# A change to a kernel

A Trainium2 kernel in raw Bass. Each change is traced through the code before it is run; then its result is given, and at the end why.

## The inputs

The reference program's inputs, by name, type and shape:

~~~text
x: float32 [4, 1024, 256]
ctx_768: float32 [4, 64, 192]
L0_xattn_Wq: float32 [256, 256]
L0_xattn_bq: float32 [256]
L0_xattn_Wk: float32 [192, 256]
L0_xattn_bk: float32 [256]
L0_xattn_Wv: float32 [192, 256]
L0_xattn_bv: float32 [256]
L0_xattn_Wo: float32 [256, 256]
L0_xattn_bo: float32 [256]
L0_ffn_gate_w: float32 [8, 256]
L0_ffn_sh_gate: float32 [512, 256]
L0_ffn_sh_up: float32 [512, 256]
L0_ffn_sh_down: float32 [256, 512]
L0_ffn_eg: float32 [8, 512, 256]
L0_ffn_eu: float32 [8, 512, 256]
L0_ffn_ed: float32 [8, 256, 512]
~~~

## The kernel

This version passes the check below. Parts that the changes do not touch are left out, as marked.

~~~python
from contextlib import ExitStack
import concourse.bass as bass
from concourse import mybir
ALU = mybir.AluOpType
ACT = mybir.ActivationFunctionType
AX = mybir.AxisListType
F32 = mybir.dt.float32
F16 = mybir.dt.float16
I32 = mybir.dt.int32
P = 128
RSQRT_LINKS = 12
MAGIC = 1597463007.0
def build(nc, x, ctx_t, wq, bq, wk, bk, wv, bv, wo, bo, gate_t, w_all, out):
    B, N, C = x.shape
    CK, BK = ctx_t.shape
    KV = BK // B
    E = w_all.shape[0] // 3 - 1
    HD = 16
    D = C // HD
    HF = C // P
    HH = HD // HF
    F = w_all.shape[2] // HF
    FC = F // P
    T = B * N
    NT = T // P
    GT = 4
    GC = GT * P
    NG = NT // GT
# ... lines 29 to 46 left out
    RT = 4
    XB = 4
    NBUF = 6
    OW = 2 * D + 2
    RP = P // RT
    x_tiles = x.rearrange("b n c -> (b n) c").rearrange("(t p) c -> p t c", p=P)
    out_tiles = out[0:T, :].rearrange("(t p) c -> p t c", p=P)
    with ExitStack() as ctx:
        def sb(name, shape, dt):
            return ctx.enter_context(nc.sbuf_tensor(name, shape, dt))
        def sem(name):
            return ctx.enter_context(nc.semaphore(name))
        bank = [ctx.enter_context(nc.psum_tensor(f"bank{i}", [P, 512], F32)) for i in range(8)]
        x_sb = sb("x_sb", [P, NT, C], F32)
        qx = sb("qx", [P, 2, HF, T], F16)
# ... lines 62 to 90 left out
        ident = sb("ident", [P, P], F16)
        gate_hl = sb("gate_hl", [P, HF, 2, E], F16)
        gate_f = sb("gate_f", [P, HF, E], F32)
        used = [0]
        def carve(shape, dt, parts=P):
            n = 1
            for s in shape:
                n *= s
            cols = n * (2 if dt in (F32, I32) else 1)
            a = arena[0:parts, used[0]:used[0] + cols]
            used[0] += (cols + 15) // 16 * 16
            assert used[0] <= E * 3 * 2 * 1024
            if dt != F16:
                a = a.bitcast(dt)
            if len(shape) == 1:
                return a
            names = "abcde"[:len(shape)]
            return a.rearrange(f"p ({' '.join(names)}) -> p {' '.join(names)}",
                               **{k: v for k, v in zip(names, shape)})
        loads_from = used[0]
        ctx_a = carve([BK], F32)
        ctx_b = carve([BK], F32, CK - P)
        ctx2_a = carve([B, 2, KV], F32)
        ctx2_b = carve([B, 2, KV], F32, CK - P)
        wk_a = carve([C], F32)
        wk_b = carve([C], F32, CK - P)
        wv_a = carve([C], F32)
        wv_b = carve([C], F32, CK - P)
        wq_f = carve([HF, C], F32)
        wo_f = carve([HF, C], F32)
        loads_to = used[0]
        wq_hl = carve([2, HF, C], F16)
        wo_hl = carve([2, HF, C], F16)
        bq_c = carve([HF], F32)
        bk_c = carve([HF], F32)
        bv_r = carve([C], F32, 1)
        bo_r = carve([C], F32, 1)
        ones_r = carve([P], F32, 1)
        ones_f = carve([P], F32)
        bo_bc = carve([C], F32)
        k_f = carve([HF, BK], F32)
        k_h = carve([HF, BK], F16)
        k_l = carve([HF, BK], F16)
        head_mask = carve([HH], F16)
        k_blk = carve([2, B, HF, HH, KV], F16)
        v_blk_h = carve([B, HD // 2, OW], F16)
        v_blk_l = carve([B, HD // 2, 2 * D], F16)
# ... lines 138 to 158 stand in the diff
        xn = carve([2, GT, C], F32)
# ... lines 160 to 170 stand in the diff
        p_l = carve([2, 4, 512], F16)
        r_sum = carve([UT, HD], F32)
        o_f = carve([2, UT, C], F32)
        o_t = carve([2, UT, 2, HF, P], F16)
        used[0] = loads_from
        o_hl = carve([2, UT, 2, C], F16)
        assert used[0] <= loads_to
        used[0] = shared_from
        x2 = carve([2, GT, C], F32)
        x2_hl = carve([XB, GT, 2, C], F16)
        route = [carve([E * NT], F32) for _ in range(7)]
        pick_et = carve([E, NT], F16)
# ... lines 183 to 186 left out
        used[0] = 12 * 2048
# ... lines 188 to 190 left out
        m1 = sb("m1", [P, NT], F32)
        m2 = sb("m2", [P, NT], F32)
        rk = sb("rk", [P, NT], F32)
        w1 = sb("w1", [P, NT], F32)
        w2 = sb("w2", [P, NT], F32)
# ... lines 196 to 200 left out
        big_end = sb("big_end", [P, E], F32)
        big_e = sb("big_e", [P, E], F32)
        small_e = sb("small_e", [P, E], F32)
        small_end = sb("small_end", [P, E], F32)
        limit_e = sb("limit_e", [P, E], F32)
# ... lines 206 to 211 stand in the diff
        h_h = h_hl[:, :, 0]
        h_l = h_hl[:, :, 1]
        r_a, r_b, pick1, pick2 = [a.rearrange("p (t e) -> p t e", e=E) for a in route[0:4]]
# ... lines 215 to 222 stand in the diff
        bo_ready = sem("bo_ready")
# ... lines 224 to 234 stand in the diff
        xnl_ready = sem("xnl_ready")
        xt_ready = sem("xt_ready")
        xt_copied = sem("xt_copied")
        q_ready = sem("q_ready")
        qf_ready = sem("qf_ready")
        qh_ready = sem("qh_ready")
        ql_ready = sem("ql_ready")
        bo_added = sem("bo_added")
# ... lines 243 to 245 left out
        mt_ready = sem("mt_ready")
        mt_copied = sem("mt_copied")
# ... lines 248 to 300 left out
        sp_y = sem("sp_y")
        sp_w = sem("sp_w")
        sp_w_mul = sem("sp_w_mul")
        wt_ready = sem("wt_ready")
        wt_stored = sem("wt_stored")
# ... lines 306 to 324 stand in the diff
        NK = len(steps)
        first_step = [steps.index((n, 0)) for n in range(NSL)]
        last_step = [first_step[n] + (1 if big[n] else 0) for n in range(NSL)]
        def buffers(n):
            q = rank_of[n] % 2
# ... lines 330 to 344 left out
        def splits_of(k):
            lo, hi = SPLITS.get(k, (0, 0))
            return range(lo, hi)
        def weights_split(eng):
            for r in range(4):
                eng.wait_ge(w_lo[r], (3 * (E + 1) + 3 - r) // 4)
        def known(u, lag):
            return 0 <= u - lag < NU
        def rsqrt(dve, link, var, ve, bit, t, y):
            link(dve.tensor_scalar(ve, var, EPS, None, ALU.add))
            link(dve.tensor_scalar(bit, ve.bitcast(I32), 1, None, ALU.logical_shift_right))
            link(dve.tensor_scalar(y.bitcast(I32), bit, -1.0, MAGIC, ALU.mult, ALU.add))
            for _ in range(3):
                link(dve.scalar_tensor_tensor(out=t, in0=y, scalar=-0.5, in1=y, op0=ALU.mult, op1=ALU.mult))
                link(dve.tensor_tensor(t, t, ve, ALU.mult))
# ... lines 360 to 389 stand in the diff
                sp.dma_start(w_stage[:, q % 4, :], w_all[q]).then_inc(w_loaded[q % 4], 16)
            for q in range(4):
                load_w(q)
            rows_t = rows_d.rearrange("(t p) c -> p t c", p=P)
            for v in range(NU):
                sp.wait_ge(ol_ready, v + 1)
                if v >= 2:
                    sp.wait_ge(y_ready, v - 1)
                for t in range(UT):
                    sp.dma_start_transpose(o_t[:, v % 2, t].rearrange("p s h q -> p (s h) q"),
# ... lines 400 to 403 left out
            def transpose_x2(g):
                sp.wait_ge(x2l_ready, g + 1)
# ... lines 406 to 419 left out
            for q in range(NG + 5, 3 * (E + 1)):
                load_w(q)
                if q == 17:
                    sp.wait_ge(wt_ready, 1)
                    sp.dma_start(rows_t[:, :, C:RW], r_b).then_inc(wt_stored, 16)
            sp.wait_ge(place_ready, 1)
            for n in range(NSL):
                for r in buffers(n):
                    sp.wait_ge(x_got[r], 16 * (uses(n) + 1))
# ... lines 429 to 434 left out
        def _(pool):
# ... lines 436 to 440 left out
            pool.memset(ones_f, 1.0).then_inc(const_ready, 1)
            pool.memset(v_blk_h, 0.0).then_inc(const_ready, 1)
            pool.memset(v_blk_l, 0.0).then_inc(const_ready, 1)
            pool.iota(rank[:, :], pattern=[[-1, E]], base=E, channel_multiplier=0,
                      allow_small_or_imprecise_dtypes=True).then_inc(const_ready, 1)
            pool.memset(tri[:, :], 1.0).then_inc(const_ready, 1)
            pool.memset(ones_h[:, :], 1.0).then_inc(const_ready, 1)
            pool.iota(tile_step[:, :], pattern=[[P, NT + 1]], base=0, channel_multiplier=0,
                      allow_small_or_imprecise_dtypes=True).then_inc(const_ready, 1)
            pool.iota(slot_no[:, 0:NBIG], pattern=[[2, NBIG]], base=0, channel_multiplier=0,
                      allow_small_or_imprecise_dtypes=True).then_inc(const_ready, 1)
            pool.iota(slot_no[:, NBIG:NSL], pattern=[[1, NSM]], base=0, channel_multiplier=0,
                      allow_small_or_imprecise_dtypes=True).then_inc(const_ready, 1)
            pool.iota(lane_iota[:, :], pattern=[[1, P]], base=0, channel_multiplier=0,
                      allow_small_or_imprecise_dtypes=True).then_inc(const_ready, 1)
            pool.iota(slot_iota[:, :], pattern=[[1, NS]], base=0, channel_multiplier=0,
                      allow_small_or_imprecise_dtypes=True).then_inc(const_ready, 1)
            pool.iota(pick_no[:, :], pattern=[[1, PICKS]], base=1, channel_multiplier=0,
                      allow_small_or_imprecise_dtypes=True).then_inc(const_ready, 1)
            pool.iota(lane_no[:, :], pattern=[[0, 1]], base=0, channel_multiplier=1,
                      allow_small_or_imprecise_dtypes=True).then_inc(const_ready, 1)
            pool.iota(dump_row[:, :], pattern=[[0, 1]], base=P + T, channel_multiplier=1,
                      allow_small_or_imprecise_dtypes=True).then_inc(const_ready, 1)
            pool.wait_ge(const_ready, 19)
            pool.affine_select(out=tri[:, :], in_=tri[:, :], compare_op=ALU.is_gt, fill=0.0, base=0,
                               pattern=[[1, P]], channel_multiplier=-1).then_inc(const_ready, 1)
            pool.affine_select(out=ident[:, :], in_=ident[:, :], compare_op=ALU.not_equal, fill=1.0, base=0,
                               pattern=[[-1, P]], channel_multiplier=1).then_inc(const_ready, 1)
            pool.affine_select(out=head_mask, in_=head_mask, compare_op=ALU.is_ge, fill=0.0, base=0,
                               pattern=[[-D, HH]], channel_multiplier=1).then_inc(const_ready, 1)
            pool.wait_ge(const_ready, 22)
            pool.affine_select(out=head_mask, in_=head_mask, compare_op=ALU.is_ge, fill=0.0, base=D - 1,
                               pattern=[[D, HH]], channel_multiplier=-1).then_inc(const_ready, 1)
            for r in range(RT):
                rows = neg_ind[r * RP:(r + 1) * RP]
                pool.wait_ge(const_ready, N_CONST - 6 + r)
                pool.affine_select(out=rows, in_=rows, compare_op=ALU.not_equal, fill=-1.0, base=-2 * r,
                                   pattern=[[-HH, HF], [-1, 2], [0, KV]],
                                   channel_multiplier=1).then_inc(const_ready, 1)
# ... lines 480 to 501 stand in the diff
                        v = u - 2
                        pool.wait_ge(oh_ready, v + 1)
                        if v >= 2:
                            pool.wait_ge(ot_got[v % 2], 16 * UT * (v // 2))
                        pool.tensor_tensor(o_hl[:, v % 2, :, 1], o_f[:, v % 2], o_hl[:, v % 2, :, 0],
                                           ALU.subtract).then_inc(ol_ready, 1)
                    if known(u, 0):
                        k = RT * u + r
# ... lines 510 to 512 left out
                        pool.tensor_tensor(p_l[:, u % 2, r], p_f[:, r], p_h[:, u % 2, r],
                                           ALU.subtract).then_inc(pl_ready, 1)
# ... lines 515 to 523 left out
            def scatter(n):
                pool.wait_ge(sp_y, n + 1)
                if n == 0:
                    pool.wait_ge(out_stored, 16 * (NG + 1))
# ... lines 528 to 530 left out
                for r, i in zip(buffers(n), columns(n)):
                    pool.indirect_dma_start(
                        out=out, out_offset=bass.IndirectOffsetOnAxis(ap=map_i[:, 1, i:i + 1], axis=0),
                        in_=y_sb[:, r], in_offset=None, compute_op=ALU.add).then_inc(y_out[r], 16)
            def store_out(g):
                pool.wait_ge(ffn_added, g + 1)
                pool.dma_start(out_tiles[:, g * GT:(g + 1) * GT, :],
                               x_sb[:, g * GT:(g + 1) * GT, :]).then_inc(out_stored, 16)
            AHEAD = 3
            for q in range(1, 3 * (E + 1), 2):
                w = w_sh[:, q] if q < 3 else w_qs[:, q - 3]
                pool.wait_ge(w_hi, q + 1)
                pool.tensor_tensor(w[:, 1], w_stage[:, q % 4, :], w[:, 0], ALU.subtract).then_inc(w_lo[q % 4], 1)
                if q == 21:
                    for g in range(NGB - 1):
                        store_out(g)
                    pool.dma_start(out[T:T + P, :], x_sb[:, 0, :]).then_inc(out_stored, 16)
                    pool.wait_ge(place_ready, 1)
                    pool.wait_ge(wt_stored, 16)
                    for r in range(XB):
                        pool.wait_ge(x2_stored[r], 16 * (NG // XB))
# ... lines 552 to 554 left out
            for g in range(NGB - 1, NG):
                store_out(g)
            for n in range(NSL):
                if n + AHEAD < NSL:
                    gather(n + AHEAD)
                if n >= 2:
                    scatter(n - 2)
            for n in range(NSL - 2, NSL):
# ... lines 563 to 607 stand in the diff
                act.wait_ge(w_loaded[q % 4], 16 * (q // 4 + 1))
                act.copy(w[:, 0], w_stage[:, q % 4, :]).then_inc(w_hi, 1)
            def exps(u, r):
                k = RT * u + r
# ... lines 612 to 614 left out
                act.activation(p_f[:, r], bank[r][:, :], ACT.Exp, scale=exp_scale).then_inc(exp_ready, 1)
            def cast_p(u, r):
                k = RT * u + r
# ... lines 618 to 620 left out
                act.copy(p_h[:, u % 2, r], p_f[:, r]).then_inc(ph_ready, 1)
            def unit(u):
# ... lines 623 to 627 left out
                if known(u, 2):
# ... lines 629 to 632 left out
                    act.copy(o_hl[:, v % 2, :, 0], o_f[:, v % 2]).then_inc(oh_ready, 1)
# ... lines 634 to 642 left out
            def norm2(g):
                if g >= 2:
                    act.wait_ge(x2l_ready, g - 1)
                for i in range(GT):
                    t = GT * g + i
                    ins = act.activation(x2[:, g % 2, i], x_sb[:, t, :], ACT.Identity,
                                         scale=rstd2[:, t:t + 1], bias=shift2[:, t:t + 1])
# ... lines 650 to 655 left out
            def shared_step(k):
# ... lines 657 to 674 left out
                act.copy(h_h[:, hc % 2], h_f[:, hc % 2]).then_inc(hh_ready, 1)
# ... lines 676 to 680 left out
            def slot_step(k):
# ... lines 682 to 686 left out
                if k >= 1 and not is_big(k - 1):
# ... lines 688 to 691 left out
                    act.copy(ht[:, m % 2], bank[4][:, :].bitcast(F16).rearrange(
                        "p (s f t) -> p s f t", s=2, f=FC)).then_inc(sp_ht_copied, 1)
                if k < NK:
# ... lines 695 to 697 left out
                    act.copy(h_sp[:, k % 3, 0], h_f[:, k % 2]).then_inc(sp_hh, 1)
            for k in range(NK + 1):
                slot_step(k)
        @block.vector
        def _(dve):
            links = [0]
            def link(ins):
# ... lines 705 to 776 stand in the diff
            dve.tensor_scalar(exp_scale, flag[:, 1:2], SCALE, None, ALU.mult).then_inc(scale_ready, 1)
            def clip(u, r):
                if known(u, 0):
                    dve.wait_ge(st_scored, RT * u + r + 1)
                    dve.tensor_scalar(bank[r][:, :], bank[r][:, :], CLIP, -CLIP, ALU.min,
                                      ALU.max).then_inc(st_clipped, 1)
            def normalise(v):
                dve.wait_ge(pv_ready, v + 1)
                for t in range(UT):
                    ins = dve.reciprocal(r_sum[:, t].rearrange("p (j h) -> p j h", h=2),
                                         bank[4 + t][:, 0:HD // 2 * OW].rearrange(
                                             "p (j w) -> p j w", w=OW)[:, :, 2 * D:OW])
# ... lines 789 to 792 left out
                for t in range(UT):
                    ins = dve.tensor_tensor(
# ... lines 795 to 806 left out
            def residual(v):
                dve.wait_ge(y_ready, v + 1)
                if v == 0:
                    dve.wait_ge(bo_added, NG)
                xu = x_sb[:, bass.ts(v, UT), :]
                dve.tensor_tensor(xu, xu, bank[6][:, :].rearrange("p (t c) -> p t c", t=UT),
                                  ALU.add).then_inc(y_added, 1)
# ... lines 814 to 1020 left out
            def add_shared(n):
                dve.wait_ge(down_used, FC * (n + 1))
                for i in range(GT // 2):
                    xt = x_sb[:, GT * n + 2 * i:GT * n + 2 * i + 2, :]
                    ins = dve.tensor_tensor(xt, xt, bank[4 + i][:, :].rearrange("p (t c) -> p t c", t=2), ALU.add)
# ... lines 1026 to 1031 left out
            def lane_weights(n):
# ... lines 1033 to 1037 left out
                dve.tensor_tensor(pick_w[:, r[0]:r[-1] + 1], held,
                                  slot_1h[:, at:at + 1, :].to_broadcast([P, len(r), E]), ALU.mult).then_inc(sp_w_mul, 1)
                dve.wait_ge(sp_w_mul, n + 1)
                dve.tensor_reduce(lane_w[:, r[0]:r[-1] + 1], pick_w[:, r[0]:r[-1] + 1], AX.X,
                                  ALU.add).then_inc(sp_w, 1)
            def slot_step(k):
                if k < NK:
# ... lines 1045 to 1047 left out
                    dve.tensor_tensor(h_f[:, k % 2], bank[2 + k % 2][:, :], act_g[:, k % 2],
                                      ALU.mult).then_inc(sp_h, 1)
                if k >= 2 and last_step[steps[k - 2][0]] == k - 2:
# ... lines 1051 to 1060 left out
                    for t, a in enumerate(r):
                        ins = dve.tensor_scalar(y_sb[:, a], bank[5 + n % 3][:, bass.ts(t, C)],
                                                lane_w[:, a:a + 1], None, ALU.mult)
                    ins.then_inc(sp_y, 1)
                if k < NK:
                    dve.wait_ge(sp_hh, k + 1)
                    dve.tensor_tensor(h_sp[:, k % 3, 1], h_f[:, k % 2], h_sp[:, k % 3, 0],
                                      ALU.subtract).then_inc(sp_hl, 1)
                if k < NK and steps[k][1] == 0:
                    lane_weights(steps[k][0])
            for k in range(NK + 2):
                slot_step(k)
        @block.tensor
# ... lines 1074 to 1147 stand in the diff
                if u > 0:
                    pe.wait_ge(exp_ready, RT * u)
                for hf in range(HF):
                    for i, (a, c) in enumerate(THREE):
                        for r in range(RT):
                            rows = slice(r * RP, (r + 1) * RP)
                            ins = mm(bank[r][:, bass.ts(hf, UC)],
                                     k_blk[rows, a, u // UB, hf, 2 * r:2 * r + 2, :].rearrange("p h k -> p (h k)"),
                                     qx[rows, c, hf, bass.ts(u, UC)], hf == 0 and i == 0, False)
                            if hf == HF - 1 and i == 2:
                                ins.then_inc(st_scored, 1)
            def subtract_max(u, r):
                pe.wait_ge(st_clipped, RT * u + r + 1)
                rows = slice(r * RP, (r + 1) * RP)
                for hf in range(HF):
                    ins = mm(bank[r][:, bass.ts(hf, UC)], neg_ind[rows, hf].rearrange("p a k -> p (a k)"),
                             m_t[rows, bass.ts(u, UC)], False, True)
                ins.then_inc(st_ready, 1)
            def weigh(u):
# ... lines 1167 to 1169 left out
                for r in range(RT):
                    pe.wait_ge(pl_ready, RT * u + r + 1)
# ... lines 1172 to 1221 left out
            def count():
# ... lines 1223 to 1382 left out
~~~

## The check

Each version is built for the chip and then run in the instruction-level simulator with its race detector on. The run must end, and the outputs must be finite and agree with the reference within bounds. A version can fail by a data race, a semaphore race, a deadlock, NaN or inf, wrong values, a read of memory that it has not written, or a refusal by the build. The simulator fills memory that was never written with NaN and refuses most reads of bytes that still belong to an earlier tile.

## Change 1, to the kernel above

~~~diff
--- before.py
+++ after.py
@@ -138,21 +138,16 @@
         neg_ind = carve([HF, 2, KV], F16)
         m_t = carve([T], F16)
         stats = carve([2, GT, 6], F32)
-        mean_var = carve([2, GT, 2], F32)
+        stats1 = carve([NT, 6], F32)
         mv2 = carve([NT, 2], F32)
         ve2 = carve([NT], F32)
         bits2 = carve([NT], I32)
         t2 = carve([NT], F32)
         rstd2 = carve([NT], F32)
         shift2 = carve([NT], F32)
-        var_eps = carve([2, GT], F32)
-        rstd = carve([2, GT], F32)
-        bits = carve([2, GT], I32)
-        newton = carve([2, GT], F32)
         q_sum = carve([NG * HF + HF], F32)
         flag = carve([4], F32)
         exp_scale = carve([1], F32)
-        carrier = carve([1], F32)
         m_raw = carve([2, GT, HD], F32)
         m_cl = carve([2, GT, RT, RP], F16)
         shared_from = used[0]
@@ -160,11 +155,7 @@
         xn_h = carve([2, GT, C], F16)
         xn_l = carve([2, GT, C], F16)
         xn_t = carve([2, 2, HF, GC], F16)
-        q_from = used[0]
         q_f = carve([2, HF, GC], F32)
-        used[0] = q_from
-        v_f = carve([B, C], F32)
-        v_hh = carve([B, C], F16)
         used[0] = shared_from
         p_f = carve([4, 512], F32)
         p_h = carve([2, 4, 512], F16)
@@ -206,6 +197,8 @@
         jump_e = sb("jump_e", [P, E], F32)
         pos_f = sb("pos_f", [P, TOP, NT], F32)
         hidden = sb("hidden", [P, 6 * GC], F32)
+        v_f = hidden[:, 0:B * C].rearrange("p (b c) -> p b c", b=B)
+        v_hh = hidden[:, B * C:B * C + B * C // 2].bitcast(F16).rearrange("p (b c) -> p b c", b=B)
         act_g = hidden[:, 0:2 * GC].rearrange("p (r n) -> p r n", r=2)
         h_f = hidden[:, 2 * GC:4 * GC].rearrange("p (r n) -> p r n", r=2)
         h_hl = hidden[:, 4 * GC:6 * GC].bitcast(F16).rearrange("p (r s n) -> p r s n", r=2, s=2)
@@ -215,8 +208,10 @@
         run_et, pos_et = [a.rearrange("p (e t) -> p e t", e=E) for a in route[4:6]]
         one_et = route[6]
         const_ready = sem("const_ready")
-        kv_loaded = sem("kv_loaded")
-        x_loaded = [sem("x_loaded0"), sem("x_loaded1")]
+        k_loaded = sem("k_loaded")
+        q_loaded = sem("q_loaded")
+        v_loaded = sem("v_loaded")
+        x_loaded = [sem(f"x_loaded{g}") for g in range(NG)]
         w_loaded = [sem(f"w_loaded{i}") for i in range(4)]
         k_ready = sem("k_ready")
         v_ready = sem("v_ready")
@@ -224,11 +219,15 @@
         k_copied = sem("k_copied")
         v_copied = sem("v_copied")
         bo_copied = sem("bo_copied")
+        wq_hi = sem("wq_hi")
+        wq_lo = sem("wq_lo")
         proj_split = sem("proj_split")
+        kh_ready = sem("kh_ready")
+        klo_ready = sem("klo_ready")
+        moments_ready = sem("moments_ready")
         kblk_ready = sem("kblk_ready")
         vblk_ready = sem("vblk_ready")
         dve_link = sem("dve_link")
-        ln1_link = sem("ln1_link")
         ln2_link = sem("ln2_link")
         xn_ready = sem("xn_ready")
         xnh_ready = sem("xnh_ready")
@@ -306,19 +305,13 @@
         block = ctx.enter_context(nc.Block())
         LAST_LAG = 4
         N_CONST = 29
-        N_KV = 17
-        def batches(eng, body):
-            body(0)
-            with eng.Fori(1, B) as b:
-                body(b)
+        N_K, N_Q, N_V = 5, 3, 9
+        AHEAD_XN = 1
+        SCORES_WITH = {2: (0,), 3: (1,), 4: (2,), 5: (3, 4), 6: (5,), 7: (6,), 8: (7,)}
+        DVE_TILES = {n: (GT - 1,) if n >= 3 else () for n in range(NG)}
         def run_units(body):
             for u in range(NU + LAST_LAG):
                 body(u)
-        def apart(eng, sem_, value, settled, count):
-            if not isinstance(value, int):
-                value = eng.to_reg(value)
-            eng.wait_ge(settled, count)
-            eng.wait_ge(sem_, value)
         big = [(n + 1) * NBIG // NSL > n * NBIG // NSL for n in range(NSL)]
         rank_of = [sum(big[:n]) if big[n] else n - sum(big[:n]) for n in range(NSL)]
         steps = [(n, st) for n in range(NSL) for st in range(2 if big[n] else 1)]
@@ -360,30 +353,31 @@
                 link(dve.scalar_tensor_tensor(out=y, in0=t, scalar=1.5, in1=y, op0=ALU.add, op1=ALU.mult))
         @block.sync
         def _(sp):
-            sp.dma_start(ctx_a, ctx_t[0:P, :]).then_inc(kv_loaded, 16)
-            sp.dma_start(ctx_b, ctx_t[P:CK, :]).then_inc(kv_loaded, 16)
-            sp.dma_start(wk_a, wk[0:P, :]).then_inc(kv_loaded, 16)
-            sp.dma_start(wk_b, wk[P:CK, :]).then_inc(kv_loaded, 16)
-            sp.dma_start(bk_c, bk).then_inc(kv_loaded, 16)
-            sp.dma_start(bq_c, bq).then_inc(kv_loaded, 16)
+            def load_x(g):
+                sp.dma_start(x_sb[:, g * GT:(g + 1) * GT, :],
+                             x_tiles[:, g * GT:(g + 1) * GT, :]).then_inc(x_loaded[g], 16)
+            sp.dma_start(ctx_a, ctx_t[0:P, :]).then_inc(k_loaded, 16)
+            sp.dma_start(wk_a, wk[0:P, :]).then_inc(k_loaded, 16)
+            sp.dma_start(ctx_b, ctx_t[P:CK, :]).then_inc(k_loaded, 16)
+            sp.dma_start(wk_b, wk[P:CK, :]).then_inc(k_loaded, 16)
+            load_x(0)
+            sp.dma_start(bk_c, bk).then_inc(k_loaded, 16)
+            sp.dma_start(wq_f, wq.rearrange("(h p) c -> p h c", p=P)).then_inc(q_loaded, 16)
+            load_x(1)
+            sp.dma_start(bq_c, bq).then_inc(q_loaded, 16)
+            sp.dma_start(bo_r, bo.rearrange("(a c) -> a c", a=1)).then_inc(q_loaded, 16)
+            for g in range(2, NG):
+                load_x(g)
             for a in range(2):
                 sp.dma_start(ctx2_a[:, :, a, :], ctx_t[0:P, :].rearrange("p (b k) -> p b k", b=B)
-                             ).then_inc(kv_loaded, 16)
+                             ).then_inc(v_loaded, 16)
                 sp.dma_start(ctx2_b[:, :, a, :], ctx_t[P:CK, :].rearrange("p (b k) -> p b k", b=B)
-                             ).then_inc(kv_loaded, 16)
-            sp.dma_start(x_sb[:, 0:GT, :], x_tiles[:, 0:GT, :]).then_inc(x_loaded[0], 16)
-            sp.dma_start(wq_f, wq.rearrange("(h p) c -> p h c", p=P)).then_inc(kv_loaded, 16)
-            sp.dma_start(wv_a, wv[0:P, :]).then_inc(kv_loaded, 16)
-            sp.dma_start(wv_b, wv[P:CK, :]).then_inc(kv_loaded, 16)
-            sp.dma_start(bv_r, bv.rearrange("(a c) -> a c", a=1)).then_inc(kv_loaded, 16)
-            sp.dma_start(bo_r, bo.rearrange("(a c) -> a c", a=1)).then_inc(kv_loaded, 16)
-            sp.dma_start(wo_f, wo.rearrange("(h p) c -> p h c", p=P)).then_inc(kv_loaded, 16)
-            sp.dma_start(gate_f[:, :, :], gate_t.rearrange("(h p) e -> p h e", p=P)).then_inc(kv_loaded, 16)
-            for g in range(1, NG):
-                if g >= 2:
-                    sp.wait_ge(x_loaded[g % 2], 16 * (g // 2))
-                sp.dma_start(x_sb[:, g * GT:(g + 1) * GT, :],
-                             x_tiles[:, g * GT:(g + 1) * GT, :]).then_inc(x_loaded[g % 2], 16)
+                             ).then_inc(v_loaded, 16)
+            sp.dma_start(wv_a, wv[0:P, :]).then_inc(v_loaded, 16)
+            sp.dma_start(wv_b, wv[P:CK, :]).then_inc(v_loaded, 16)
+            sp.dma_start(bv_r, bv.rearrange("(a c) -> a c", a=1)).then_inc(v_loaded, 16)
+            sp.dma_start(wo_f, wo.rearrange("(h p) c -> p h c", p=P)).then_inc(v_loaded, 16)
+            sp.dma_start(gate_f[:, :, :], gate_t.rearrange("(h p) e -> p h e", p=P)).then_inc(v_loaded, 16)
             def load_w(q):
                 if q >= 4:
                     sp.wait_ge(w_lo[q % 4], q // 4)
@@ -480,22 +474,39 @@
             for h2 in range(2):
                 pool.wait_ge(const_ready, N_CONST - 2 + h2)
                 pool.memset(v_blk_h[h2 * KV:(h2 + 1) * KV, :, :, 2 * D + h2:2 * D + h2 + 1], 1.0).then_inc(const_ready, 1)
+            pool.wait_ge(const_ready, N_CONST)
+            pool.wait_ge(wq_hi, 1)
+            pool.tensor_tensor(wq_hl[:, 1], wq_f, wq_hl[:, 0], ALU.subtract).then_inc(wq_lo, 1)
+            def normal_low(n):
+                pool.wait_ge(xnh_ready, n + 1)
+                if n >= 2:
+                    pool.wait_ge(xt_ready, n - 1)
+                pool.tensor_tensor(xn_l[:, n % 2], xn[:, n % 2], xn_h[:, n % 2], ALU.subtract).then_inc(xnl_ready, 1)
+            def add_bo(n):
+                xg = x_sb[:, bass.ts(n, GT), :]
+                pool.tensor_tensor(xg, xg, bo_bc.unsqueeze(1).to_broadcast([P, GT, C]),
+                                   ALU.add).then_inc(bo_added, 1)
+            def query_low(n):
+                for hf in range(HF):
+                    pool.wait_ge(qh_ready, HF * n + hf + 1)
+                    pool.tensor_tensor(qx[:, 1, hf, bass.ts(n, GC)], q_f[:, n % 2, hf],
+                                       qx[:, 0, hf, bass.ts(n, GC)], ALU.subtract).then_inc(ql_ready, 1)
+            def key_low(b):
+                pool.wait_ge(kh_ready, 2)
+                for hf in range(HF):
+                    pool.tensor_tensor(
+                        k_blk[:, 1, b, hf],
+                        k_l[:, hf, bass.ts(b, KV)].unsqueeze(1).to_broadcast([P, HH, KV]),
+                        head_mask.unsqueeze(2).to_broadcast([P, HH, KV]), ALU.mult).then_inc(klo_ready, 1)
+            normal_low(0)
             pool.wait_ge(bo_copied, 1)
-            def phase1(b):
-                for s in range(2):
-                    n = 2 * b + s
-                    pool.wait_ge(xnh_ready, n + 1)
-                    if not isinstance(b, int):
-                        pool.wait_ge(xt_ready, GT * (n - 1))
-                    pool.tensor_tensor(xn_l[:, s], xn[:, s], xn_h[:, s], ALU.subtract).then_inc(xnl_ready, 1)
-                    xg = x_sb[:, bass.ts(n, GT), :]
-                    pool.tensor_tensor(xg, xg, bo_bc.unsqueeze(1).to_broadcast([P, GT, C]),
-                                       ALU.add).then_inc(bo_added, 1)
-                    for hf in range(HF):
-                        pool.wait_ge(qh_ready, HF * n + hf + 1)
-                        pool.tensor_tensor(qx[:, 1, hf, bass.ts(n, GC)], q_f[:, s, hf],
-                                           qx[:, 0, hf, bass.ts(n, GC)], ALU.subtract).then_inc(ql_ready, 1)
-            batches(pool, phase1)
+            for n in range(NG):
+                if n + 1 < NG:
+                    normal_low(n + 1)
+                add_bo(n)
+                query_low(n)
+                if 1 <= n <= B:
+                    key_low(n - 1)
             def unit(u):
                 for r in range(RT):
                     if r == 2 and known(u, 2):
@@ -563,45 +574,66 @@
                 scatter(n)
         @block.scalar
         def _(act):
+            act.wait_ge(q_loaded, 16 * N_Q)
+            act.copy(wq_hl[:, 0], wq_f).then_inc(wq_hi, 1)
             for hf in range(HF):
                 act.wait_ge(k_ready, hf + 1)
                 act.activation(k_f[:, hf], bank[hf][:, 0:BK], ACT.Identity, bias=bk_c[:, hf:hf + 1],
                                accum_out=q_sum[:, NG * HF + hf:NG * HF + hf + 1]).then_inc(k_copied, 1)
-            for b in range(B):
+            act.wait_ge(bo_ready, 1)
+            act.copy(bo_bc, bank[7][:, 0:C]).then_inc(bo_copied, 1)
+            act.wait_ge(const_ready, N_CONST)
+            def normal(n):
+                act.wait_ge(moments_ready, 1 if n < 2 else 2)
+                if n >= 2:
+                    act.wait_ge(xnl_ready, n - 1)
+                for i in range(GT):
+                    t = GT * n + i
+                    if i not in DVE_TILES[n]:
+                        ins = act.activation(xn[:, n % 2, i], x_sb[:, t, :], ACT.Identity,
+                                             scale=rstd2[:, t:t + 1], bias=shift2[:, t:t + 1])
+                ins.then_inc(xn_ready, 1)
+                act.wait_ge(xn_ready, n + 1 + sum(len(DVE_TILES[m]) > 0 for m in range(n + 1)))
+                if n >= 2:
+                    act.wait_ge(xt_ready, n - 1)
+                act.copy(xn_h[:, n % 2], xn[:, n % 2]).then_inc(xnh_ready, 1)
+            def copy_xt(n):
+                act.wait_ge(xt_ready, n + 1)
+                if n >= 2:
+                    act.wait_ge(q_ready, HF * (n - 1))
+                for a in range(2):
+                    act.copy(xn_t[:, n % 2, :, :, bass.ts(a, 2 * P)].rearrange("p s h (i t) -> p i s h t", i=2),
+                             bank[a][:, :].bitcast(F16).rearrange("p (i s h t) -> p i s h t", i=2, s=2, h=HF)
+                             ).then_inc(xt_copied, 1)
+            def query(n):
+                for hf in range(HF):
+                    act.wait_ge(q_ready, HF * n + hf + 1)
+                    if n >= 2:
+                        act.wait_ge(ql_ready, HF * (n - 2) + hf + 1)
+                    act.activation(q_f[:, n % 2, hf], bank[2 + hf][:, :], ACT.Identity, bias=bq_c[:, hf:hf + 1],
+                                   accum_out=q_sum[:, HF * n + hf:HF * n + hf + 1]).then_inc(qf_ready, 1)
+                for hf in range(HF):
+                    act.wait_ge(qf_ready, HF * n + hf + 1)
+                    act.copy(qx[:, 0, hf, bass.ts(n, GC)], q_f[:, n % 2, hf]).then_inc(qh_ready, 1)
+            def copy_max(n):
+                act.wait_ge(mt_ready, n + 1)
+                act.copy(m_t[:, bass.ts(n, GC)], bank[6][:, bass.ts(n % 2, 256)].bitcast(F16)).then_inc(mt_copied, 1)
+            def copy_v(b):
                 act.wait_ge(v_ready, b + 1)
-                act.copy(v_f[:, b], bank[2 + b][:, 0:C]).then_inc(v_copied, 1)
-            act.wait_ge(bo_ready, 1)
-            act.copy(bo_bc, bank[6][:, 0:C]).then_inc(bo_copied, 1)
-            act.wait_ge(const_ready, N_CONST)
-            def phase1(b):
-                loop = not isinstance(b, int)
-                for s in range(2):
-                    n = 2 * b + s
-                    act.wait_ge(xn_ready, n + 1)
-                    if loop:
-                        act.wait_ge(xt_ready, GT * (n - 1))
-                    act.copy(xn_h[:, s], xn[:, s]).then_inc(xnh_ready, 1)
-                    for i in range(GT):
-                        act.wait_ge(xt_ready, GT * n + i + 1)
-                        if loop and i == 0:
-                            act.wait_ge(q_ready, HF * (n - 1))
-                        act.copy(xn_t[:, s, :, :, bass.ts(i, P)],
-                                 bank[i % 2][:, 0:256].bitcast(F16).rearrange("p (s h t) -> p s h t", s=2, h=HF)
-                                 ).then_inc(xt_copied, 1)
-                    for hf in range(HF):
-                        act.wait_ge(q_ready, HF * n + hf + 1)
-                        if loop:
-                            act.wait_ge(ql_ready, HF * (n - 2) + hf + 1)
-                        act.activation(q_f[:, s, hf], bank[2 + hf][:, :], ACT.Identity, bias=bq_c[:, hf:hf + 1],
-                                       accum_out=q_sum[:, bass.ds(HF * n + hf, 1)]).then_inc(qf_ready, 1)
-                        act.wait_ge(qf_ready, HF * n + hf + 1)
-                        act.copy(qx[:, 0, hf, bass.ts(n, GC)], q_f[:, s, hf]).then_inc(qh_ready, 1)
-                    if loop or s == 1:
-                        act.wait_ge(mt_ready, n)
-                        act.copy(m_t[:, bass.ts(n - 1, GC)], bank[6][:, 0:256].bitcast(F16)).then_inc(mt_copied, 1)
-            batches(act, phase1)
-            act.wait_ge(mt_ready, NG)
-            act.copy(m_t[:, bass.ts(NG - 1, GC)], bank[6][:, 0:256].bitcast(F16)).then_inc(mt_copied, 1)
+                act.copy(v_f[:, b], bank[7][:, 0:C]).then_inc(v_copied, 1)
+            normal(0)
+            for n in range(NG):
+                copy_xt(n)
+                if n + 1 < NG:
+                    normal(n + 1)
+                query(n)
+                if 2 <= n < 2 + B:
+                    copy_v(n - 2)
+                for j in SCORES_WITH.get(n - 1, ()):
+                    if j >= 1:
+                        copy_max(j - 1)
+            for j in range(SCORES_WITH[NG - 1][0], NG):
+                copy_max(j)
             act.wait_ge(scale_ready, 1)
             def split_hi(q):
                 w = w_sh[:, q] if q < 3 else w_qs[:, q - 3]
@@ -705,72 +737,78 @@
                 links[0] += 1
                 ins.then_inc(dve_link, 1)
                 dve.wait_ge(dve_link, links[0])
-            dve.wait_ge(kv_loaded, 16 * N_KV)
-            for w, hl in ((wq_f, wq_hl), (wo_f, wo_hl), (gate_f[:, :, :], gate_hl[:, :, :, :].rearrange("p h s e -> p s h e"))):
-                link(dve.tensor_copy(hl[:, 0], w))
-                dve.tensor_tensor(hl[:, 1], w, hl[:, 0], ALU.subtract).then_inc(proj_split, 1)
+            def moments1(g):
+                dve.wait_ge(x_loaded[g], 16)
+                for i in range(GT):
+                    ins = dve.bn_stats(stats1[:, GT * g + i], x_sb[:, GT * g + i, :])
+                link(ins)
+                for i in range(GT):
+                    ins = dve.bn_aggr(mv2[:, GT * g + i], stats1[:, GT * g + i])
+                return ins
+            def scale_and_shift(t, ins):
+                link(ins)
+                rsqrt(dve, link, mv2[:, t, 1], ve2[:, t], bits2[:, t], t2[:, t], rstd2[:, t])
+                dve.scalar_tensor_tensor(out=shift2[:, t], in0=mv2[:, t, 0], scalar=-1.0, in1=rstd2[:, t],
+                                         op0=ALU.mult, op1=ALU.mult).then_inc(moments_ready, 1)
+            moments1(0)
+            scale_and_shift(slice(0, 2 * GT), moments1(1))
             dve.wait_ge(k_copied, HF)
             dve.wait_ge(const_ready, N_CONST)
-            link(dve.tensor_copy(k_h, k_f))
-            link(dve.tensor_tensor(k_l, k_f, k_h, ALU.subtract))
-            for sp_, kk in ((0, k_h), (1, k_l)):
-                for b in range(B):
-                    for hf in range(HF):
-                        dve.tensor_tensor(
-                            k_blk[:, sp_, b, hf],
-                            kk[:, hf, bass.ts(b, KV)].unsqueeze(1).to_broadcast([P, HH, KV]),
-                            head_mask.unsqueeze(2).to_broadcast([P, HH, KV]), ALU.mult).then_inc(kblk_ready, 1)
-            dve.wait_ge(v_copied, B)
-            link(dve.tensor_copy(v_hh, v_f))
-            for h2 in range(2):
-                r = slice(h2 * KV, (h2 + 1) * KV)
-                c = slice(h2 * D, (h2 + 1) * D)
-                vf = v_f[r].rearrange("p b (j h d) -> p b j h d", h=2, d=D)[:, :, :, h2, :]
-                vh = v_hh[r].rearrange("p b (j h d) -> p b j h d", h=2, d=D)[:, :, :, h2, :]
-                dve.tensor_copy(v_blk_h[r, :, :, c], vh).then_inc(vblk_ready, 1)
-                dve.tensor_tensor(v_blk_l[r, :, :, c], vf, vh, ALU.subtract).then_inc(vblk_ready, 1)
-            LN1_LINKS = 2 * GT + RSQRT_LINKS
-            def row_max(n, s):
+            dve.tensor_copy(k_h, k_f).then_inc(kh_ready, 1)
+            dve.wait_ge(kh_ready, 1)
+            dve.tensor_tensor(k_l, k_f, k_h, ALU.subtract).then_inc(kh_ready, 1)
+            for b in range(B):
+                for hf in range(HF):
+                    dve.tensor_tensor(
+                        k_blk[:, 0, b, hf],
+                        k_h[:, hf, bass.ts(b, KV)].unsqueeze(1).to_broadcast([P, HH, KV]),
+                        head_mask.unsqueeze(2).to_broadcast([P, HH, KV]), ALU.mult).then_inc(kblk_ready, 1)
+            for g in range(2, NG):
+                ins = moments1(g)
+            scale_and_shift(slice(2 * GT, NT), ins)
+            def normal(n):
+                if DVE_TILES[n]:
+                    dve.wait_ge(moments_ready, 1 if n < 2 else 2)
+                    if n >= 2:
+                        dve.wait_ge(xnl_ready, n - 1)
+                    for i in DVE_TILES[n]:
+                        t = GT * n + i
+                        ins = dve.tensor_scalar(xn[:, n % 2, i], x_sb[:, t, :], mv2[:, t, 0:1], rstd2[:, t:t + 1],
+                                                ALU.subtract, ALU.mult)
+                    ins.then_inc(xn_ready, 1)
+            def row_max(n):
                 for i in range(GT):
                     for hf in range(HF):
                         dve.wait_ge(smax_ready, HF * (GT * n + i) + hf + 1)
-                        dve.tensor_reduce(m_raw[:, s, i, bass.ts(hf, HH)],
+                        dve.tensor_reduce(m_raw[:, n % 2, i, bass.ts(hf, HH)],
                                           bank[4 + hf][:, :].rearrange("p (h k) -> p h k", h=HH),
                                           AX.X, ALU.max).then_inc(smax_used, 1)
                 dve.wait_ge(smax_used, HF * GT * (n + 1))
-                if not (isinstance(n, int) and n < 1):
-                    dve.wait_ge(mt_ready, n)
-                dve.tensor_scalar(m_cl[:, s, :, :, 0:HD], m_raw[:, s].unsqueeze(2).to_broadcast([P, GT, RT, HD]),
+                if n >= 2:
+                    dve.wait_ge(mt_ready, n - 1)
+                dve.tensor_scalar(m_cl[:, n % 2, :, :, 0:HD], m_raw[:, n % 2].unsqueeze(2).to_broadcast([P, GT, RT, HD]),
                                   -CLIP, CLIP, ALU.max, ALU.min).then_inc(mcl_ready, 1)
-            def phase1(b):
-                loop = not isinstance(b, int)
-                for s in range(2):
-                    n = 2 * b + s
-                    seen = [LN1_LINKS * n]
-                    def link1(ins, hold=True):
-                        seen[0] = seen[0] + 1
-                        ins.then_inc(ln1_link, 1)
-                        if hold:
-                            dve.wait_ge(ln1_link, seen[0])
-                    apart(dve, x_loaded[s], 16 * (b + 1), k_copied, HF)
-                    for i in range(GT):
-                        link1(dve.bn_stats(stats[:, s, i], x_sb[:, bass.ds(GT * n + i, 1), :].squeeze(1)),
-                              i == GT - 1)
-                    dve.memset(carrier, 0.0)
-                    for i in range(GT):
-                        link1(dve.bn_aggr(mean_var[:, s, i], stats[:, s, i]), i == GT - 1)
-                    rsqrt(dve, link1, mean_var[:, s, :, 1], var_eps[:, s], bits[:, s], newton[:, s], rstd[:, s])
-                    if loop:
-                        dve.wait_ge(xnl_ready, n - 1)
-                    for i in range(GT):
-                        ins = dve.tensor_scalar(xn[:, s, i], x_sb[:, bass.ds(GT * n + i, 1), :].squeeze(1),
-                                                mean_var[:, s, i, 0:1], rstd[:, s, i:i + 1],
-                                                ALU.subtract, ALU.mult)
-                    ins.then_inc(xn_ready, 1)
-                    if loop or s == 1:
-                        row_max(n - 1, 1 - s)
-            batches(dve, phase1)
-            row_max(NG - 1, 1)
+            for n in range(3):
+                normal(n)
+            for n in range(NG):
+                if n + 3 < NG:
+                    normal(n + 3)
+                row_max(n)
+                if n == 5:
+                    dve.wait_ge(v_loaded, 16 * N_V)
+                    for w, hl in ((wo_f, wo_hl), (gate_f[:, :, :], gate_hl[:, :, :, :].rearrange("p h s e -> p s h e"))):
+                        link(dve.tensor_copy(hl[:, 0], w))
+                        dve.tensor_tensor(hl[:, 1], w, hl[:, 0], ALU.subtract).then_inc(proj_split, 1)
+                if n == 6:
+                    dve.wait_ge(v_copied, B)
+                    link(dve.tensor_copy(v_hh, v_f))
+                    for h2 in range(2):
+                        r = slice(h2 * KV, (h2 + 1) * KV)
+                        c = slice(h2 * D, (h2 + 1) * D)
+                        vf = v_f[r].rearrange("p b (j h d) -> p b j h d", h=2, d=D)[:, :, :, h2, :]
+                        vh = v_hh[r].rearrange("p b (j h d) -> p b j h d", h=2, d=D)[:, :, :, h2, :]
+                        dve.tensor_copy(v_blk_h[r, :, :, c], vh).then_inc(vblk_ready, 1)
+                        dve.tensor_tensor(v_blk_l[r, :, :, c], vf, vh, ALU.subtract).then_inc(vblk_ready, 1)
             dve.wait_ge(flag_ready, 1)
             link(dve.tensor_reduce(flag[:, 0:1], bank[7][:, 0:HF * NG + HF], AX.X, ALU.add))
             link(dve.tensor_tensor(flag[:, 1:2], flag[:, 0:1], flag[:, 0:1], ALU.is_equal))
@@ -1074,74 +1112,90 @@
         def _(pe):
             def mm(o, a, b, first, last, check=False):
                 return pe.matmul(o, a, b, start=first, stop=last, skip_group_check=not check)
-            pe.wait_ge(kv_loaded, 16 * N_KV)
+            pe.wait_ge(k_loaded, 16 * N_K)
             pe.wait_ge(const_ready, N_CONST)
             for hf in range(HF):
                 mm(bank[hf][:, 0:BK], wk_a[:, bass.ts(hf, P)], ctx_a, True, False)
                 mm(bank[hf][:, 0:BK], wk_b[:, bass.ts(hf, P)], ctx_b, False, True).then_inc(k_ready, 1)
-            for b in range(B):
-                o = bank[2 + b][:, 0:C]
+            pe.wait_ge(q_loaded, 16 * N_Q)
+            mm(bank[7][:, 0:C], ones_r, bo_r, True, True).then_inc(bo_ready, 1)
+            def value_rows(b):
+                pe.wait_ge(v_loaded, 16 * N_V)
+                if b == 0:
+                    pe.wait_ge(bo_copied, 1)
+                else:
+                    pe.wait_ge(v_copied, b)
+                o = bank[7][:, 0:C]
                 mm(o, ctx2_a[:, b].rearrange("p a k -> p (a k)"), wv_a, True, False)
                 mm(o, ctx2_b[:, b].rearrange("p a k -> p (a k)"), wv_b, False, False)
                 mm(o, ones_r, bv_r, False, True).then_inc(v_ready, 1)
-            mm(bank[6][:, 0:C], ones_r, bo_r, True, True).then_inc(bo_ready, 1)
-            pe.wait_ge(proj_split, 3)
-            pe.wait_ge(kblk_ready, 2 * B * HF)
-            pe.wait_ge(v_copied, B)
-            pe.wait_ge(bo_copied, 1)
             THREE = ((0, 0), (0, 1), (1, 0))
-            def row_scores(b, n, s):
+            def row_scores(n):
+                if n == 0:
+                    pe.wait_ge(kblk_ready, B * HF)
                 for i in range(GT):
                     for hf in range(HF):
                         pe.wait_ge(qh_ready, HF * n + hf + 1)
-                        if not (isinstance(n, int) and n == 0 and i == 0):
+                        if n > 0 or i > 0:
                             pe.wait_ge(smax_used, HF * (GT * n + i) + hf - 1)
                         mm(bank[4 + hf][:, :], qx[:, 0, hf, bass.ts(GT * n + i, P)],
-                           k_blk[:, 0, bass.ds(b, 1), hf].rearrange("p a h k -> p (a h k)"),
+                           k_blk[:, 0, n * B // NG, hf].rearrange("p h k -> p (h k)"),
                            True, True).then_inc(smax_ready, 1)
-            def max_t(n, s):
+            def max_t(n):
                 pe.wait_ge(mcl_ready, n + 1)
-                if not (isinstance(n, int) and n == 0):
-                    pe.wait_ge(mt_copied, n)
+                if n >= 2:
+                    pe.wait_ge(mt_copied, n - 1)
                 for i in range(GT):
-                    ins = pe.transpose(bank[6][:, 64 * i:64 * i + 64].bitcast(F16),
-                                       m_cl[:, s, i].rearrange("p r h -> p (r h)"), ident[:, :])
+                    c = 256 * (n % 2) + 64 * i
+                    ins = pe.transpose(bank[6][:, c:c + 64].bitcast(F16),
+                                       m_cl[:, n % 2, i].rearrange("p r h -> p (r h)"), ident[:, :])
                 ins.then_inc(mt_ready, 1)
-            def phase1(b):
-                loop = not isinstance(b, int)
-                for s in range(2):
-                    n = 2 * b + s
-                    if loop or s == 1:
-                        row_scores(b if s == 1 else b - 1, n - 1, 1 - s)
-                    pe.wait_ge(xnl_ready, n + 1)
-                    for i in range(GT):
-                        if loop or s > 0 or i > 1:
-                            pe.wait_ge(xt_copied, GT * n + i - 1)
-                        for sp_ in range(2):
-                            src = (xn_h, xn_l)[sp_]
-                            for hf in range(HF):
-                                c = (sp_ * HF + hf) * 64
-                                ins = pe.transpose(bank[i % 2][:, c:c + 64].bitcast(F16),
-                                                   src[:, s, i, bass.ts(hf, P)], ident[:, :])
-                        ins.then_inc(xt_ready, 1)
-                    pe.wait_ge(xt_copied, GT * (n + 1))
-                    for hf in range(HF):
-                        if loop or s > 0:
-                            pe.wait_ge(qf_ready, HF * (n - 1) + hf + 1)
-                        for i, (a, c) in enumerate(THREE):
-                            for cc in range(HF):
-                                ins = mm(bank[2 + hf][:, :], wq_hl[:, a, cc, bass.ts(hf, P)], xn_t[:, s, c, cc],
-                                         i == 0 and cc == 0, i == 2 and cc == HF - 1)
-                        ins.then_inc(q_ready, 1)
-                    if loop or s == 1:
-                        max_t(n - 1, 1 - s)
-            batches(pe, phase1)
-            row_scores(B - 1, NG - 1, 1)
+            def transpose_xn(n):
+                pe.wait_ge(xnl_ready, n + 1)
+                if n == 0:
+                    pe.wait_ge(k_copied, HF)
+                else:
+                    pe.wait_ge(xt_copied, 2 * n)
+                for i in range(GT):
+                    for sp_ in range(2):
+                        src = (xn_h, xn_l)[sp_]
+                        for hf in range(HF):
+                            c = (i % 2) * 256 + (sp_ * HF + hf) * 64
+                            ins = pe.transpose(bank[i // 2][:, c:c + 64].bitcast(F16),
+                                               src[:, n % 2, i, bass.ts(hf, P)], ident[:, :])
+                ins.then_inc(xt_ready, 1)
+            def query(n):
+                if n == 0:
+                    pe.wait_ge(wq_lo, 1)
+                pe.wait_ge(xt_copied, 2 * (n + 1))
+                for hf in range(HF):
+                    if n > 0:
+                        pe.wait_ge(qf_ready, HF * (n - 1) + hf + 1)
+                    for i, (a, c) in enumerate(THREE):
+                        for cc in range(HF):
+                            ins = mm(bank[2 + hf][:, :], wq_hl[:, a, cc, bass.ts(hf, P)], xn_t[:, n % 2, c, cc],
+                                     i == 0 and cc == 0, i == 2 and cc == HF - 1)
+                    ins.then_inc(q_ready, 1)
+            def scores_with(n):
+                for j in SCORES_WITH.get(n, ()):
+                    row_scores(j)
+                    if j >= 1:
+                        max_t(j - 1)
+            for n in range(NG):
+                transpose_xn(n)
+                scores_with(n)
+                query(n)
+                if 1 <= n <= B:
+                    value_rows(n - 1)
+            scores_with(NG)
             pe.wait_ge(qf_ready, NG * HF)
+            pe.wait_ge(v_copied, B)
             mm(bank[7][:, 0:HF * NG + HF], ones_f, q_sum, True, True).then_inc(flag_ready, 1)
-            max_t(NG - 1, 1)
+            max_t(NG - 1)
             pe.wait_ge(mt_copied, NG)
             pe.wait_ge(ql_ready, NG * HF)
+            pe.wait_ge(klo_ready, B * HF)
+            pe.wait_ge(proj_split, 2)
             pe.wait_ge(vblk_ready, 4)
             pe.wait_ge(scale_ready, 1)
             def scores(u):
~~~

### Trace

1. The hunks, in diff order:
- Carves: `stats1`, `[NT, 6]`, comes in. `mean_var`, `var_eps`, `rstd`, `bits`, `newton` and `carrier` go.
- `v_f` and `v_hh` move from the shared arena to `hidden`; `q_f` keeps its size.
- Semaphores: `kv_loaded` splits into `k_loaded`, `q_loaded`, `v_loaded`; `x_loaded` becomes one per group; `wq_hi`, `wq_lo`, `kh_ready`, `klo_ready`, `moments_ready` are added; `ln1_link` goes.
- Constants: `N_K, N_Q, N_V`, `SCORES_WITH`, `DVE_TILES`; `batches` and `apart` go.
- sync: loads are reordered.
- gpsimd: low part of wq, `normal_low`, `add_bo`, `query_low`, `key_low`, unrolled.
- scalar: `normal`, `copy_xt` (banks 0, 1), `query` (banks 2, 3), `copy_max` (bank 6), `copy_v` (bank 7).
- vector: `moments1`, part of `normal`, `row_max`, late wo, gate and v splits.
- tensor: `value_rows` in bank 7, `row_scores`, `max_t` with two halves of bank 6, `transpose_xn`, `query`, `scores_with`.

2. Sizes. The printed `SCORES_WITH` ends with key 8 holding score 7, and `scores_with(NG)` must run the last group, so NG = 8. The old code paired `n = 2 * b + s`, so B = 4. `GT` is 4, NT is 32 and T is 4096. `Ident` transposes of `c = (i % 2) * 256 + ...` reach column 512 in the last case, which is the bank's end.

3. Do the load counts add up? `k_loaded` gets ctx_a, wk_a, ctx_b, wk_b, bk_c: 5. `q_loaded` gets wq_f, bq_c, bo_r: 3. `v_loaded` gets 4 from the ctx2 loop, then wv_a, wv_b, bv_r, wo_f, gate_f: 9. Each wait asks for the full total, and each `x_loaded[g]` has one DMA with a wait at 16. The Trainium skill's DMA page warns about two DMAs in flight sharing a semaphore when a partial count is awaited; here only full totals are awaited.

4. Space. `stats1` adds 32·6·4 = 768 bytes. Removed are 64 bytes for `mean_var`, 4·32 for the four rsqrt pieces, and `carrier`. The growth is under 1 KiB, and the total cannot be formed from the printed lines. `v_f` ends at B·C = 1024 columns of `hidden` and `v_hh` at 1536, inside 6·GC = 3072.

5. Is bank 7 safe? `bo_ready` comes first, `act.copy(bo_bc, ...)` gives `bo_copied`, and `value_rows(0)` waits for it. `value_rows(b)` waits `v_copied >= b`. At PE trip 2, `value_rows(1)` needs `copy_v(0)`, which follows ACT `query(2)`. PE `query(2)` was issued before `value_rows(1)`, so that wait is met. The flag matmul waits `v_copied, B`.

6. Banks 0 and 1: the k result is read by ACT, and `transpose_xn(0)` waits `k_copied, HF`. Later trips wait `xt_copied, 2 * n`, all copies of the group before. Banks 2 and 3: `query(n)` waits `qf_ready, HF * (n - 1) + hf + 1`. For n = 1, hf = 0 that is 3 with HF = 2? HF·0 + 0 + 1 = 1 is the correct value, the first activation of group 0. Both banks are guarded.

7. Who increments `xn_ready`? ACT increments it once per group, and DVE once per group from n = 3. ACT at n = 3 waits for 3 + 1 + 1 = 5. Intended: ACT 0 to 3 and DVE 3. Can DVE's group 4 count instead of ACT's own group 3? DVE `normal(4)` follows `row_max(0)` and waits `xnl_ready >= 3`, that is `normal_low(2)`. `row_max(0)` needs `row_scores(0)`, issued in PE trip 2 after `transpose_xn(2)`. ACT `normal(3)` follows `copy_xt(2)`, after the same transposes. Nothing orders ACT's group 3 activations before DVE's group 4 increment, so 3 + 2 = 5 could also meet the wait. By durations this is unlikely: three ACT instructions against eight reductions. It stands as a possible semaphore race.

8. Is the two-half use of bank 6 a collision? `max_t(1)` has no `mt_copied` wait. ACT `copy_max(0)` runs in ACT trip 4 (`SCORES_WITH.get(3)` = (1,)), after ACT `query(4)`. That needs PE `query(4)`, issued after `scores_with(4)`, which holds `max_t(1)`. Matmuls complete in program order per the Trainium skill's TensorE page, so the write precedes the read.

9. The same dependency raises the reverse question: does any `max_t` wait for a copy that ACT places after its query of the same trip? PE trips:
- trip 3: `row_scores(1)`, `max_t(0)`, no wait on `mt_copied`.
- trip 4: `row_scores(2)`, `max_t(1)`, no such wait.
- trip 5, `SCORES_WITH[5]` = (3, 4): `row_scores(3)`, `max_t(2)` with `pe.wait_ge(mt_copied, n - 1)` = 1; then `row_scores(4)`, `max_t(3)` with `mt_copied >= 2`.

10. ACT side. Trip 3 takes `SCORES_WITH.get(2)` = (0,), and `if j >= 1` skips it. Trip 4 gives `copy_max(0)`, `mt_copied` = 1. Trip 5 takes (2,), giving `copy_max(1)`, `mt_copied` = 2. In trip 5 the order is `copy_xt(5)`, `normal(6)`, `query(5)`, then the `copy_v` branch (n = 5 gives `copy_v(3)`), then `copy_max(1)`.

11. Closing the loop. `max_t(2)` passes, since `copy_max(0)` needs only PE `query(4)`. `max_t(3)` needs `copy_max(1)`. That comes after ACT `query(5)`, whose first wait is `act.wait_ge(q_ready, HF * 5 + 1)` = 11. PE has raised `q_ready` to 10 after trips 0 to 4. The 11th increment is in PE `query(5)`, and the PE stream runs `transpose_xn(n)`, `scores_with(n)`, `query(n)`. So it stands behind the `mt_copied` wait of `max_t(3)`. PE waits for ACT and ACT waits for PE.

12. Could another increment release either? `mt_copied` is incremented only in `copy_max` among the printed lines, and `q_ready` only in PE `query`. Both engines issue their waits in order. DVE's `row_max(3)` needs `mt_ready >= 2`, reached by `max_t(1)`, and `row_max(4)` needs 3, reached by `max_t(2)`; DVE does not break the cycle. It is closed on every schedule.

13. Remaining places. GpSimd touches only SBUF operands. `kh_ready` reaches 2 before `key_low` reads `k_l`. `proj_split` now reaches 2 and PE waits 2; wq has `wq_lo`. `klo_ready` reaches B·HF and is awaited before scores. `vblk_ready` reaches 4. DVE's v split waits `v_copied, B` after `row_max(6)`, which the hang prevents from being reached.

14. Weighing. The `xn_ready` count in step 7 is a possible race that depends on timing or on how strictly the detector treats it, though it lies earlier in the run. The cycle in PE and ACT trip 5 holds on every schedule. The forecast is a deadlock: PE at `mt_copied >= 2`, ACT at `q_ready >= 11`.

Verdict before the run: it deadlocks (chance of passing: 3 in 100).

### Result

The version failed with a semaphore race.

~~~text
SemaphoreRace: Activation (I-1578) waits for semaphore $132 xn_ready >= 3, which can be met by DVE (I-3097) (incremented it to 3) and also by Activation (I-1576) (incremented it to 4): on hardware the wait may pass after either.
~~~

## Trying a fix

Activation waits for `xn_ready >= 3` in `normal(2)`: three ACT groups, no DVE one. DVE's group 3 increment can be the third, because `normal(3)` waits only for `moments_ready >= 2` and `xnl_ready >= 2`, both reachable before ACT's group 2. Step 7 saw the shared counter, but at wait 5. DVE's `normal(n)` must follow ACT's wait of group n - 1. The copy to `xn_h` comes after that wait, so `xnh_ready >= n` supplies the order for every group. Steps 9 to 11 hold: `max_t(3)` needs `copy_max(1)`, behind ACT `query(5)`. `SCORES_WITH.get(n - 1, ())` also never yields `copy_max(5)`: the loop ends at 4, the tail starts at 6. Reading key n cures both.

~~~diff
--- before.py
+++ after.py
@@ -630,5 +630,5 @@
                 if 2 <= n < 2 + B:
                     copy_v(n - 2)
-                for j in SCORES_WITH.get(n - 1, ()):
+                for j in SCORES_WITH.get(n, ()):
                     if j >= 1:
                         copy_max(j - 1)
@@ -772,4 +772,5 @@
                     if n >= 2:
                         dve.wait_ge(xnl_ready, n - 1)
+                    dve.wait_ge(xnh_ready, n)
                     for i in DVE_TILES[n]:
                         t = GT * n + i
~~~

Every DVE increment of `xn_ready` now follows the ACT wait it could have met. DVE `normal(7)` needs ACT trip 5, hence scores up to 2, whose maxima DVE has already taken, so no cycle appears. Copies 0 to 7 each occur once, and `max_t(3)` finds `copy_max(1)` in ACT trip 4. Remaining risks: copies and transposes may overlap on different halves of bank 6, and the space total and left-out lines are unseen. Chance of passing: 77 in 100.

The patched version failed with a data race.

~~~text
PsumBankConflict: PSUM bank conflict (core 0): PE WRITE(bank6) and the earlier Activation READ(bank6) both use PSUM bank 6, partitions 0-31, and nothing orders them: the earlier instruction is Activation instruction #54 and engine PE is only synchronized with Activation instructions through #53. Two engines may not access one 2048-byte PSUM bank within the same 32-partition quadrant at the same time, reads included and whether or not their bytes overlap (here partitions 0-127 on Activation and 0-127 on PE): the bank is one single-ported RAM per partition and the hardware does not arbitrate. On trn2 the NEFF runs to completion and NRT reports TRAINIUM_NC_ERROR_TYPE_PSUM_COLLISION (NRT_EXEC_COMPLETED_WITH_ERR, code 1004), a colliding read can return corrupted data and a colliding Activation or DVE write is mostly dropped; measured for every pairing of a PE write, an Activation read or write and a DVE read or write in one block, clean across quadrants and across banks. Order the two with a semaphore wait, or put them on different banks. (neuron-cc's scheduler fences such pairs, in a pas
~~~

### A second try, on top of the first

The run no longer shows the first fault; another, hidden behind it, shows, and the first patch moved copies without ordering the whole bank. Activation reads bank 6 while PE writes it. In `max_t(n)` the wait `mt_copied >= n - 1` guards only the half that it reuses, and `max_t(1)` has none, so `copy_max(n - 1)` and `max_t(n)` can meet in one single-ported bank. That comes from the `256 * (n % 2)` halves. `max_t(n)` has to wait for `mt_copied >= n`. In trip 5, however, `max_t(3)` would then need `copy_max(2)`, which ACT reaches only after `query(5)`, and PE issues its own `query(5)` after `scores_with(5)`: a cycle. Moving ACT's copies before `query(n)` breaks it, since they need only `scores_with(n)`.

~~~diff
--- before.py
+++ after.py
@@ -627,10 +627,10 @@
                 if n + 1 < NG:
                     normal(n + 1)
+                for j in SCORES_WITH.get(n, ()):
+                    if j >= 1:
+                        copy_max(j - 1)
                 query(n)
                 if 2 <= n < 2 + B:
                     copy_v(n - 2)
-                for j in SCORES_WITH.get(n, ()):
-                    if j >= 1:
-                        copy_max(j - 1)
             for j in range(SCORES_WITH[NG - 1][0], NG):
                 copy_max(j)
@@ -1145,6 +1145,6 @@
             def max_t(n):
                 pe.wait_ge(mcl_ready, n + 1)
-                if n >= 2:
-                    pe.wait_ge(mt_copied, n - 1)
+                if n >= 1:
+                    pe.wait_ge(mt_copied, n)
                 for i in range(GT):
                     c = 256 * (n % 2) + 64 * i
~~~

Every transposed group now waits for all earlier copies from bank 6. In trip 5 ACT reaches `copy_max(2)` after `normal(6)`. The scores there need DVE `normal(7)`, whose `xnh_ready >= 7` follows that `normal(6)` and whose `xnl_ready >= 6` follows `normal(5)`, both without `query(5)`, so no cycle closes. The tail waits for 6 and 7 are met by copies 5 and 6. Banks 0 to 5 and 7 recount as guarded. The left-out lines and the values remain a risk. Chance of passing: 82 in 100.

The patched version passed the check.

The check confirms the last patched version, which was not run on a chip. The patch cures the faults and keeps the reordered phase, but gives up overlap of copies and transposes in bank 6; the offset `256 * (n % 2)` now serves no purpose. The second try's "another, hidden behind it" is wrong: the first patch made this conflict. Until then `max_t(1)` preceded `copy_max(0)`, and with `copy_max(5)` missing, `copy_max(6)` was the sixth copy, which the wait of `max_t(7)` for 6 covered. The moved and added copies removed both orders. The hunk for the missing copy was not tested alone.

## Why change 1 failed

A wait must not be one that different increments can meet in either order, unless it counts them all. An increment that the wait did not count is safe once it is ordered after that wait, or after the increments that the wait counted; the new `xnh_ready` wait gives the first. In the kernel before the change only DVE incremented `xn_ready`.

Bank 6 has its own rule: two engines on one bank and quadrant need an order even where their bytes differ. Before the change `max_t(n)` waited `mt_copied >= n`, so each copy ended before the next transposes. The change relaxed this to the half being reused; where its copies stood in ACT's stream still kept the pairs apart, until the first patch moved them.

The order that the old DVE-only count gave also covered ACT's read in `act.copy(xn_h...)`, which now reads ACT's own last writes. The Trainium skill's VectorE page says a same-engine read-after-write needs a semaphore, but its ScalarE measurement is of an accumulator output used as `scale`. In group 2 the copy reaches the last tile only after 768 elements. Whether a chip would return stale data without the exact wait is unclear, not run.

The trace in hindsight. Step 7 had the right semaphore and mechanism but tested only n = 3. It skipped n = 2, where `DVE_TILES` is empty yet DVE `normal(3)`, issued before `row_max(0)`, already increments. It then called the race unlikely "By durations", which the code's ordering does not support; step 14 repeated this by ranking a later certain hang above it.

The cycle of steps 9 to 12 holds up on recount. It was not run, since the first check stopped at the race and the first patch already moved the copies. The patched version lacks it: `max_t(3)` waits for three copies, and `copy_max(2)` stands before ACT `query(5)`.

Step 8 holds for the changed code. Step 10 stopped at trip 5; counting on to the tail shows that `copy_max(5)` is never called, so PE's wait for `NG` copies could not have been met.

To carry over. When a change lets a second engine increment a semaphore that one engine used to raise, check every wait value, including those before the second engine's first intended share, for how far that engine can run ahead. Settle it by ordering lines rather than durations. When a PSUM tile is split into halves of one bank, keep any two engines that use the same quadrants ordered over the whole bank.
